# Multi-layer image network with Strassen-style matrix products and state-space scan

A Trainium2 kernel in Tile, and a series of changes to it. Each change is traced through the code, then its result is given.

The kernel runs an image network in layers, and its large channel products `W1` in the layer `l1` and `WX` and `WR` in `l2` are split into seven block products per group by `multiply`, with operand sets built by `b_sets`. In `l2` the `WX` product feeds a convolution and token rows stored in DRAM; the `WR` product is cut into 112 units that run partly in the drain loop and partly beside the token scan. `put2b` copies a PSUM bank into an `rg` tile on ScalarE, `add2b` adds a second bank on VectorE and lists the tile in `silus`, and `activate` applies Silu and stores it to `res_d`. Tracked tile accesses supply the semaphores, and `tc.manual_schedule` keeps the listed engines in the order of the code. Pool meanwhile gathers and scatters tokens and forms the weight sums for later products.

## The inputs

The reference program's inputs, by name, type and shape:

~~~text
x: float32 [1, 1024, 64, 64]
L0_conv_log_A: float32 [64]
L0_conv_dt_w: float32 [1, 64]
L0_conv_dt_b: float32 [1]
L0_conv_ln_w: float32 [64, 64]
L0_conv_ln_b: float32 [64, 64]
L1_conv_weight: float32 [1024, 1024]
L1_conv_bias: float32 [1024, 1]
L2_conv_in_proj_w: float32 [3072, 1024]
L2_conv_in_proj_b: float32 [3072]
L2_conv_dw_w: float32 [1024, 1, 3]
L2_conv_dw_b: float32 [1024]
L2_conv_dbc_w: float32 [34, 1024]
L2_conv_dbc_b: float32 [34]
L2_conv_A_log: float32 [2, 8]
L2_conv_Dparam: float32 [2]
L2_conv_mobius: float32 [2, 4]
L2_conv_out_proj_w: float32 [1024, 1024]
L2_conv_out_proj_b: float32 [1024]
L3_conv_weight: float32 [1024, 1024]
L3_conv_bias: float32 [1024, 1]
~~~

## The kernel

This version passes the check below. Parts that the changes do not touch are left out, as marked.

~~~python
from contextlib import ExitStack
import numpy as np
import concourse.bass as bass
import concourse.tile as tile
from concourse import mybir
from concourse._compat import with_exitstack
F32 = mybir.dt.float32
BF16 = mybir.dt.bfloat16
I32 = mybir.dt.int32
AF = mybir.ActivationFunctionType
ALU = mybir.AluOpType
AX = mybir.AxisListType
PSUM = bass.MemoryType.PSUM
DRAM = bass.MemoryType.DRAM
P = 128
C = 1024
HW = 64
N = HW * HW
CT = C // P
NB = 8
FB = N // NB
TPB = FB // P
NT = N // P
R = FB // HW
HEADS, S, DH = 2, 8, 512
NF = 1 + 2 * S
OI = 3 * C // P
FAR = 1e30
LC = P // HEADS
LT = LC - S
NK = -(-N // LT)
NF2 = 3 * HEADS * S
HS = HEADS * S
BW = 64 + NF2
MW = 66
NSPEC = HEADS * S + 1
W1, WX, WR, WG, WO, W3 = range(6)
NW = 3
KH = CT // 2
OG = 2
NG = KH // OG
NP = NB // 2
QB = FB // 2
QO = OG * P
SIDES = {"P1": (0, "b11"), "P2": (1, "b21"), "P6": (4, "t2"), "P7": (5, "t3"), "P5": (3, "t1"),
         "P4": (2, "t4"), "P3": (6, "b22")}
ORDER_A = ["P1", "P2", "P6", "P7", "P5", "P4", "P3"]
ORDER_B = ["P1", "P3", "P2", "P6", "P7", "P5", "P4"]
HN = N // 2
T0 = HN // P
TR = HW // 2
TW = HW // T0
CH = 2
NPIECE = T0 // 4
_PAR = [("b1", CT), ("bin", OI), ("dww", 3 * CT), ("dwb", CT), ("bout", CT), ("b3", CT),
        ("logA", 2), ("lnw", NT), ("lnb", NT), ("dtw", T0), ("dtb", 1),
        ("Alog", S), ("D", 1), ("mob", 4 * HEADS), ("dbcb", HEADS * NF)]
_CST = [("ident", P), ("fold", LC), ("same", P), ("upto", LC), ("far", LC), ("eye", LC), ("eye8", S),
# ... lines 59 to 66 left out
PAR, NPAR = _columns(_PAR)
CST, NCST = _columns(_CST)
@with_exitstack
def tile_net(ctx: ExitStack, tc: tile.TileContext, x, par_d, cst_d, w_d, w2_d, dbcw_d, out):
    nc = tc.nc
    const = ctx.enter_context(tc.tile_pool(name="const", bufs=1))
    psum = ctx.enter_context(tc.tile_pool(name="psum", bufs=2, space=PSUM))
    gemm = [None]
    def ps_tp(name):
        return psum.tile([P, FB], F32, tag="tp", name=name)
    dram = ctx.enter_context(tc.tile_pool(name="dram", bufs=1, space=DRAM))
    def ps_tile(tag, bufs, name):
        pool = psum if tag == "tp" else phase[0]
        return pool.tile([P, FB], F32, tag=tag, bufs=bufs, name=name)
    x0_d, x1_d, x2_d = (dram.tile([C, N], F32, name=f"x{i}_d") for i in range(3))
    s_d = [[[dram.tile([P, KH * OG * P], F32, name=f"s{m}_{g}_{i}_d") for i in range(4)]
            for g in range(NG)] for m in range(NW)]
    s2_d = {m: dram.tile([7, 7, P, 2 * QO], F32, name=f"s2_{m}_d") for m in (WG, WO, W3)}
    res_d = dram.tile([C, N], F32, name="res_d")
    tok_d = dram.tile([HEADS * N + NSPEC, DH + NF2], F32, name="tok_d")
    y_d = dram.tile([HEADS * N + P * NK, DH], F32, name="y_d")
    perm_d = dram.tile([HEADS * N, 1], I32, name="perm_d")
    cst = const.tile([P, NCST], F32, name="cst")
    nc.sync.dma_start(cst, cst_d)
    par = const.tile([P, NPAR], F32, name="par")
    nc.sync.dma_start(par, par_d)
    ident = cst[:, CST["ident"]]
    def pcol(name, i, rows=P):
        at = PAR[name].start + i
        return par[:rows, at : at + 1]
    X = [None] * NB
    places = [2, 3, 0, 1]
    def load(nb, d):
        at = places.pop(0)
        places.append(at)
        X[nb] = image[:, :, at * FB : (at + 1) * FB]
        nc.sync.dma_start(X[nb], d[:, nb * FB : (nb + 1) * FB].rearrange("(ct p) n -> p ct n", p=P))
    def save(nb, d):
        nc.scalar.dma_start(d[:, nb * FB : (nb + 1) * FB].rearrange("(ct p) n -> p ct n", p=P), X[nb])
    small = ctx.enter_context(tc.tile_pool(name="small", bufs=2))
    images = ExitStack()
    xpool = images.enter_context(tc.tile_pool(name="xres", bufs=1))
    image = xpool.tile([P, CT, HN], F32, name="image")
    E_ = mybir.EngineType
    stats = const.tile([P, CT, NB, 6], F32, name="stats")
    def take_stats(nb, ct):
        return nc.vector.bn_stats(stats[:, ct, nb, :], X[nb][:, ct, :])
    eps5 = const.tile([P, 1], F32, name="eps5")
    nc.vector.memset(eps5, 1e-5)
    exp_ln = nc.scalar.preload_act_table_set("natural_log_exp_and_others")
    def finish_of(steps):
        while True:
            try:
# ... lines 120 to 122 left out
    def rsqrt(v, n, name, rows=P):
        r = small.tile([P, CT], F32, tag="rs_r", name=f"{name}_r")[:rows, :n]
        t = small.tile([P, CT], F32, tag="rs_t", name=f"{name}_t")[:rows, :n]
# ... lines 126 to 132 left out
    def moments(name, ct0=0, n=CT):
        mv = small.tile([P, 2, CT], F32, tag="gn_mv", name=f"{name}_mv")
        for ct in range(n):
            nc.vector.bn_aggr(mv[:, :, ct], stats[:, ct0 + ct].rearrange("p a b -> p (a b)"))
        return mv[:, 0, :n], mv[:, 1, :n]
    def group_norm(name):
        return finish_of(norm_steps(name, *moments(name)))
    def norm_steps(name, mean, var, n=CT, layernorm=False):
        def tile_(what):
            return small.tile([P, CT], F32, tag=f"gn_{what}", name=f"{name}_{what}")[:, :n]
# ... lines 143 to 163 left out
    src = const.tile([P, NK], I32, name="src")
    dst_ = const.tile([P, NK], I32, name="dst")
    nc.vector.tensor_copy(src, cst[:, CST["from"]].to_broadcast([P, NK]))
    nc.vector.tensor_copy(dst_, cst[:, CST["to"]])
    diag = const.tile([P, LC], F32, name="diag")
    nc.vector.tensor_scalar(diag, cst[:, CST["eye"]], pcol("D", 0), None, ALU.mult)
    with tc.tile_pool(name="spec", bufs=1) as sp:
        rows = sp.tile([NSPEC, DH + NF2], F32, name="spec")
# ... lines 172 to 174 left out
    lines = [const.tile([HEADS * NT, 2, P], F32, name=f"lines{i}") for i in range(2)]
    turned_ = [const.tile([P, 2, HEADS * NT], F32, name=f"turned{i}") for i in range(2)]
    swap = [const.tile([P, 2, P // 2], F32, name=f"swap{i}") for i in range(2)]
    order_i = const.tile([HEADS * NT, P], I32, name="order_i")
    nc.gpsimd.iota(order_i, pattern=[[1, P]], base=0, channel_multiplier=P)
    def make_scores():
        gx, gy = cst[:, CST["gx"]], cst[:, CST["gy"]]
        m4 = par[:, PAR["mob"]].rearrange("p (h i) -> p h i", h=HEADS)
        det = small.tile([P, 2, HEADS], F32, tag="mb_det", name="mb_det")
        for i in range(2):
            nc.vector.tensor_tensor(det[:, i], m4[:, :, i], m4[:, :, 3 - i], ALU.mult)
        dd = small.tile([P, HEADS], F32, tag="mb_d", name="mb_d")
# ... lines 187 to 190 left out
        ms = small.tile([P, HEADS, 4], F32, tag="mb_ms", name="mb_ms")
        nc.vector.tensor_tensor(ms, m4, rs.unsqueeze(2).to_broadcast([P, HEADS, 4]), ALU.mult)
        def t(name):
            return small.tile([P, HEADS, NT], F32, tag=f"mb_{name}", name=f"mb_{name}", bufs=1)
        def tt(out, a, b, op):
            nc.vector.tensor_tensor(out, a, b, op)
        def m(i):
            return ms[:, :, i : i + 1].to_broadcast([P, HEADS, NT])
# ... lines 199 to 231 left out
            def two(x):
                v = x.rearrange("p (u s l) -> p u s l", s=2, l=2 ** bit)
                return v[:, :, 0], v[:, :, 1]
# ... lines 235 to 241 left out
            def like(x):
                return x.rearrange("p (u l) -> p u l", l=2 ** bit)
# ... lines 244 to 254 left out
        def negate(v):
            eng.tensor_scalar(v, v, -1.0, None, ALU.mult)
# ... lines 257 to 302 left out
    def sort_on(quiet, n=2):
        for _ in range(n):
            was = coming[0]
            if was is None or (was == "compare" and not quiet):
                return
            coming[0] = next(order, None)
            if "turn" in (was, coming[0]):
                return
    def pause(n, first=None):
        yield first
        for _ in range(n - 1):
            yield
    def sum_weights(m, pool, dma, parts=2, lag=(0, 0)):
        half = KH * OG * P // parts
        for g, at in ((g, slice(i * half, (i + 1) * half)) for g in range(NG) for i in range(parts)):
            def t(name, src=None):
                w = pool.tile([P, half], F32, tag=f"s_{name}", name=f"s{m}_{g}_{name}_{at.start}", bufs=1)
                if src is not None:
                    dma.dma_start(w, src)
                return w
            a = [t(f"a{i}", w_d[m, g, i][:, at]) for i in range(4)]
            yield from pause(1 + lag[0])
            s3 = t("s3")
            nc.gpsimd.tensor_tensor(s3, a[0], a[2], ALU.subtract)
            nc.gpsimd.tensor_tensor(a[2], a[2], a[3], ALU.add)
            nc.gpsimd.tensor_tensor(a[0], a[2], a[0], ALU.subtract)
            nc.gpsimd.tensor_tensor(a[1], a[1], a[0], ALU.subtract)
            yield from pause(1 + lag[1], True)
            for d, w in zip(s_d[m][g], (a[2], a[0], s3, a[1])):
                dma.dma_start(d[:, at], w)
            yield
    def sum_weights2(m, pool, dma, width=P, lag=(0, 0)):
        eng = nc.gpsimd
        def sub(out, a, b):
            eng.tensor_tensor(out, a, b, ALU.subtract)
        for c in range(2 * QO // width):
            at = slice(c * width, (c + 1) * width)
            w = pool.tile([P, 7, 4, width], F32, tag="s2", name=f"s2_{m}_{c}", bufs=1)
            for i, block in ((0, 0), (1, 1), (2, 3), (5, 2)):
                dma.dma_start(w[:, i], w2_d[m - NW, 4 * block : 4 * block + 4, :, at].rearrange("j p e -> p j e"))
            yield from pause(1 + lag[0])
            eng.tensor_tensor(w[:, 3], w[:, 5], w[:, 2], ALU.add)
            sub(w[:, 5], w[:, 0], w[:, 5])
            sub(w[:, 4], w[:, 3], w[:, 0])
            sub(w[:, 6], w[:, 1], w[:, 4])
            if lag[1] is not None:
                yield from pause(1 + lag[1], True)
            for j, block in enumerate((0, 1, 3)):
                dma.dma_start(s2_d[m][3:, j, :, at].rearrange("i p e -> p i e"), w[:, 3:, block])
            if lag[1] is None:
                yield True
            a11, a12, a21, a22 = (w[:, :, j] for j in range(4))
            eng.tensor_tensor(a22, a21, a22, ALU.add)
            sub(a21, a11, a21)
            sub(a11, a22, a11)
            sub(a12, a12, a11)
            if lag[1] is not None:
                yield from pause(1 + lag[1], True)
            for j, v in ((3, a22), (4, a11), (5, a21), (6, a12)):
                dma.dma_start(s2_d[m][:, j, :, at].rearrange("i p e -> p i e"), v)
            yield
    mean0 = const.tile([P, CT], F32, name="mean0")
    sum0 = const.tile([P, CT, 2 * NPIECE], F32, name="sum0")
    sq0 = const.tile([P, CT, 2 * NPIECE], F32, name="sq0")
    with tc.issue_after(exp_ln.ins), tc.tile_pool(name="l0x", bufs=2) as lx, \
            tc.tile_pool(name="l0x2", bufs=1) as lx2, \
            tc.tile_pool(name="wsum0", bufs=1, side="right") as wsum0, \
            tc.tile_pool(name="l0", bufs=2) as l0, tc.tile_pool(name="ps0", bufs=2, space=PSUM) as ps0, \
            tc.manual_schedule(engines={E_.DVE, E_.Activation, E_.Pool, E_.PE, E_.SP}):
        NU, NI = CT // CH * 2, CT // CH * 2 * NPIECE
        low = {}
        def half(u):
            c, h = divmod(u, 2)
            return image[:, c * CH : (c + 1) * CH, :] if h else low[c]
        def bring(u):
            c, h = divmod(u, 2)
            if h == 0:
                low[c] = (lx if c in (1, 2) else lx2).tile([P, CH, HN], F32, tag="low", name=f"low{c}")
            nc.sync.dma_start(half(u), x[c * CH * P : (c + 1) * CH * P, h * HN : (h + 1) * HN].rearrange(
                "(ct p) n -> p ct n", p=P))
        def keep(c):
            return nc.sync.dma_start(x0_d[c * CH * P : (c + 1) * CH * P, :HN].rearrange(
                "(ct p) n -> p ct n", p=P), low[c])
        for u in (0, 1, 2, 3, 4, 5, 7):
            bring(u)
        negA0 = const.tile([P, 2], F32, name="negA0")
        nc.scalar.activation(negA0, par[:, PAR["logA"]], AF.Exp)
        nc.vector.tensor_scalar_mul(negA0, negA0, -1.0)
        negA = const.tile([P, S], F32, name="negA")
        nc.scalar.activation(negA, par[:, PAR["Alog"]], AF.Exp)
        nc.vector.tensor_scalar_mul(negA, negA, -1.0)
        dtm = l0.tile([P, T0, P], F32, name="dtm", bufs=1)
        for t in range(T0):
            nc.gpsimd.tensor_scalar(dtm[:, t, :], cst[:, CST["row"]], pcol("dtw", t), None, ALU.mult)
        carry = l0.tile([P, 2, T0], F32, name="carry", bufs=1)
        nc.vector.memset(sum0, 0.0)
        nc.vector.memset(sq0, 0.0)
        nmean0 = l0.tile([P, CT], F32, name="nmean0", bufs=1)
# ... lines 401 to 414 left out
        def normalize(n):
# ... lines 416 to 418 left out
            xn[n] = l0.tile([P, 2, TR, HW // 4], F32, tag=f"xn{k}", name=f"xn{n}")
            part = half(u)[:, k, :].rearrange("p (r a g w) -> p a g r w", r=TR, a=2, g=2)[:, q]
            nc.scalar.activation(xn[n], part, AF.Identity, bias=bias[:, k : k + 1], scale=scale[:, k : k + 1])
        def tile_in(u, t, k):
            v = xn[4 * u + CH * (t // 8) + k].rearrange("p g r w -> p (g r w)")
            return v.rearrange("p (g b j) -> p g j b", g=2, j=4)[:, t // 4 % 2, t % 4]
        def turn_in(i, share):
            u, g = divmod(i, NPIECE)
            XT[i] = l0.tile([P, 4, CH * P], F32, tag="xt", name=f"xt{i}", bufs=10)
# ... lines 428 to 441 left out
        def row_dt(i):
            u, g = divmod(i, NPIECE)
            if g == 0:
                PD[u] = ps0.tile([P, FB], F32, tag="pd", name=f"pd{u}")
# ... lines 446 to 448 left out
        def decay(u, step):
            if step == 0:
                e = l0.tile([P, CH * P], F32, tag="e", name=f"e{u}", bufs=1)
                m = l0.tile([P, CH * P], F32, tag="m", name=f"m{u}", bufs=1)
# ... lines 453 to 461 left out
            else:
                A[u] = ps0.tile([P, FB], F32, tag="a", name=f"a{u}")
# ... lines 464 to 477 left out
        def turn_back(i):
            PB[i] = []
            for k in range(CH):
                pb = ps0.tile([P, 4, P], F32, tag="pb", name=f"pb{i}_{k}")
# ... lines 482 to 493 left out
        def squares(u, j, g=None):
# ... lines 495 to 497 left out
            junk = l0.tile([P, HN // 2], BF16, tag="junk", name=f"junk{u}_{j}_{g}", bufs=1)
# ... lines 499 to 506 left out
        LEAD = 7
# ... lines 508 to 586 left out
        mean1 = const.tile([P, CT], F32, name="mean1")
        var1 = const.tile([P, CT], F32, name="var1")
        off = l0.tile([P, CT], F32, name="off", bufs=1)
# ... lines 590 to 598 left out
    wpool = one_step.enter_context(tc.tile_pool(name="wts", bufs=5, reuse_waits="tile"))
    gemm.append(one_step.enter_context(tc.tile_pool(name="gemm", bufs=2, space=PSUM)))
    bpool = one_step.enter_context(tc.tile_pool(name="bsets", bufs=KH, reuse_waits="tile"))
    turn_ = [0]
    def b_tile(name, k, pair):
        return bpool.tile([P, FB], F32, tag=name, name=f"{name}_{pair}_{k}")
    def b_sets(B, make, first=False, eng=None):
        def plain(name, row, col):
            B[name] = []
            for k in range(KH):
                t = b_tile(name, k, B["name"])
                make(t, row * KH + k, col)
                B[name].append(t)
        def comb(name, one, two, ks, eng):
            if name not in B:
                B[name] = [b_tile(name, k, B["name"]) for k in range(KH)]
            for k in ks:
                eng.tensor_tensor(B[name][k], B[one][k], B[two][k], ALU.subtract)
        slow = nc.vector if first else eng or nc.gpsimd
        plain("b21", 1, 0)
        yield
        plain("b11", 0, 0)
        yield
        plain("b22", 1, 1)
        yield
        plain("t1", 0, 1)
        comb("t1", "t1", "b11", range(KH), nc.vector)
        yield
        comb("t2", "b22", "t1", range(KH), slow)
        yield
        for name, one, two in (("t3", "t2", "b11"), ("t4", "b21", "t2")):
            for ks in ((0, 1), (2, 3)):
                comb(name, one, two, ks, eng or nc.gpsimd)
                yield
    def weights(m, g, i):
        w = wpool.tile([P, KH, OG * P], F32, tag="w", name=f"w{m}_{g}_{i}")
# ... lines 635 to 638 left out
    def multiply(m, B, put, add, fine=False):
        for g in range(NG):
            one, two = ("A", "B") if turn_[0] == 0 else ("B", "A")
            turn_[0] ^= 1
            def banks(tag, what):
                return [gemm[-1].tile([P, FB], F32, tag=tag, name=f"mm{what}_{m}_{B['name']}_{g}_{i}")
                        for i in range(OG)]
            def product(to, i, name, fresh):
                w = weights(m, g, i)
                for o in range(OG):
                    for k in range(KH):
                        nc.tensor.matmul(to[o], w[:, k, o * P : (o + 1) * P], B[name][k],
                                         start=(fresh and k == 0), stop=(k == KH - 1),
                                         skip_group_check=True)
                    if fine and o == 0:
                        yield True
            def out(fn, row, col, ps):
                for o in range(OG):
                    fn(row * KH + g * OG + o, col, ps[o])
            b = banks(two, 2)
            yield from product(b, 1, "b21", True)
            out(put, 0, 0, b)
            yield
            a = banks(one, 1)
            yield from product(a, 0, "b11", True)
            out(add, 0, 0, a)
            yield
            b = banks(two, 3)
            yield from product(b, 6, "b22", True)
            out(put, 0, 1, b)
            yield
            yield from product(a, 4, "t2", False)
            out(put, 1, 0, a)
            yield
            b = banks(two, 7)
            yield from product(b, 5, "t3", True)
            out(put, 1, 1, b)
            yield
            yield from product(a, 3, "t1", False)
            out(add, 0, 1, a)
            out(add, 1, 1, a)
            yield
            yield from product(b, 2, "t4", False)
            out(add, 1, 0, b)
            yield
    last_B = [None]
    def run(pairs, mats, make, put, add, before=None, after=None, last_eng=None, fine=False, tell=False, B=None):
        def sets(i):
            B = {"name": f"{mats[0]}_{pairs[i]}"}
            def steps():
                if before is not None:
                    before(pairs[i])
                yield from b_sets(B, lambda t, ct, col: make(t, ct, 2 * pairs[i] + col), first=(i == 0),
                                  eng=last_eng if i == len(pairs) - 1 else None)
            return B, steps()
        if B is None:
            B, steps = sets(0)
            for _ in range(5):
                next(steps)
        else:
            steps = iter(())
        for i, pair in enumerate(pairs):
            late = steps
            nxt, steps = sets(i + 1) if i + 1 < len(pairs) else (None, iter(()))
            left = 7 * NG * len(mats)
            for m in mats:
                for half in multiply(m, B, lambda o, c, ps: put(m, o, 2 * pair + c, ps),
                                     lambda o, c, ps: add(m, o, 2 * pair + c, ps), fine):
                    if half:
                        yield True
                        continue
                    if tell:
                        yield False
                    left -= 1
                    next(steps if left < 5 else late, None)
                    yield
            if after is not None:
                after(pair)
            last_B[0], B = B, nxt
    def normed(norm):
        scale, bias = norm
        def make(t, ct, nb, eng=[0]):
            sc, bi = scale[:, ct : ct + 1], bias[:, ct : ct + 1]
            nc.scalar.activation(t, X[nb][:, ct, :], AF.Identity, bias=bi, scale=sc)
        return make
    def pointwise(name, m, bias_name, order, src, dst):
        norm = finish_of(norm_steps(f"gn{name}", mean1, var1))
        def before(pair):
            for nb in (2 * pair, 2 * pair + 1):
                if X[nb] is None:
                    load(nb, src)
        def put(m, o, nb, ps):
            part = X[nb][:, o, :]
            nc.vector.scalar_tensor_tensor(part, ps, pcol(bias_name, o), part, ALU.add, ALU.add)
        def add(m, o, nb, ps):
            part = X[nb][:, o, :]
            nc.vector.tensor_tensor(part, ps, part, ALU.add)
            take_stats(nb, o)
        def after(pair):
            for nb in (2 * pair, 2 * pair + 1):
                save(nb, dst)
        yield from run(order, [m], normed(norm), put, add, before, after)
    sum_pool = tc.tile_pool(name="sums", bufs=1, side="right")
    sum1 = sum_pool.__enter__()
    def forget(pairs):
        for pair in pairs:
            X[2 * pair] = X[2 * pair + 1] = None
    EARLY, LATE = [0, 1], [2, 3]
    forget(EARLY)
    order = sort_work()
    coming[0] = next(order)
    sums = (busy for f in (sum_weights(WR, sum1, nc.scalar, lag=(1, 1)),
                               sum_weights2(WG, sum1, nc.scalar, lag=(1, 1))) for busy in f)
    with tc.manual_schedule(engines={E_.DVE, E_.PE, E_.Pool, E_.Activation}):
        for i, _ in enumerate(pointwise("l1", W1, "b1", [3, 2] + EARLY, x0_d, x1_d)):
            busy = next(sums, None) if i % 14 < 13 else None
            sort_on(not busy and 3 < i % 14 < 13)
        for _ in sums:
            pass
    sum_pool.__exit__(None, None, None)
    norm2 = group_norm("gn2")
    def before2(pair):
        for nb in (2 * pair, 2 * pair + 1):
            if X[nb] is None:
                load(nb, x1_d)
    rg_pool = tc.tile_pool(name="l2r", bufs=2)
    rg_pools = [rg_pool.__enter__()]
    part, silus = {}, []
    def put2b(m, o, nb, ps):
        part[o, nb] = rg_pools[-1].tile([P, FB], F32, tag="rg", name=f"rg{o}_{nb}")
        nc.scalar.copy(part[o, nb], ps)
    def add2b(m, o, nb, ps):
        r = part.pop((o, nb))
        nc.vector.tensor_tensor(r, ps, r, ALU.add)
        silus.append((o, nb, r))
    def activate(n):
        for o, nb, r in silus[:n]:
            nc.scalar.activation(r, r, AF.Silu, bias=pcol("bin", CT + o))
        for o, nb, r in silus[:n]:
            nc.sync.dma_start(res_d[o * P : (o + 1) * P, nb * FB : (nb + 1) * FB], r)
        del silus[:n]
    with tc.tile_pool(name="l2a", bufs=2) as pa, tc.tile_pool(name="l2a2", bufs=1) as pa2, \
            tc.tile_pool(name="ps2a", bufs=1, space=PSUM) as psa:
        NV = P + HEADS * NF
        both = pa.tile([P, CT, NV], F32, name="both", bufs=1)
        row = pa2.tile([P, 2 * TPB + 1, HEADS, NF2], F32, name="row", bufs=1)
        carry = pa.tile([P, CT, 2], F32, name="carry", bufs=1)
        end = pa.tile([P, CT], F32, name="end", bufs=1)
        xs, done, accs = {}, {}, {}
        dbcb = par[:, PAR["dbcb"]]
        def tok_rows(t0, q, n, c0, h):
            return tok_d[h * N + t0 : h * N + t0 + q * P, c0 : c0 + n].rearrange("(q p) c -> p q c", p=P)
        def conv(o, nb):
# ... lines 792 to 794 left out
            cv = psa.tile([P, FB], F32, tag="cv", name=f"cvp{n}", bufs=2)
            if side == 1:
                nc.vector.tensor_copy(carry[:, o, :], xo[:, 2 * FB :])
            at = side * FB
            nc.scalar.activation(cv, xo[:, at : at + FB], AF.Identity, bias=pcol("dwb", o),
                                 scale=pcol("dww", 3 * o))
            for t in (1, 2):
                nc.vector.scalar_tensor_tensor(cv, xo[:, at + t : at + t + FB], pcol("dww", 3 * o + t), cv,
                                               ALU.mult, ALU.add)
            if nb == NB - 1:
                e = end[:, o : o + 1]
                nc.vector.tensor_scalar(e, xo[:, 2 * FB : 2 * FB + 1], pcol("dww", 3 * o), pcol("dwb", o),
                                        ALU.mult, ALU.add)
                nc.vector.scalar_tensor_tensor(e, xo[:, 2 * FB + 1 :], pcol("dww", 3 * o + 1), e,
                                               ALU.mult, ALU.add)
            return o, nb, cv
        def turn(o, nb, cv):
# ... lines 812 to 815 left out
            xt = pa.tile([P, TPB, NV], F32, tag="xt", name=f"l2xt{n}", bufs=3)
# ... lines 817 to 822 left out
            if pair not in accs:
                accs[pair] = pa.tile([P, 2 * TPB + 1, HEADS * NF], F32, tag="acc", name=f"acc{pair}", bufs=2)
# ... lines 825 to 834 left out
        def put2a(m, o, nb, ps):
            pair, side = divmod(nb, 2)
            if side == 0:
                xs[o] = pa.tile([P, 2 + 2 * FB], F32, tag="xs", name=f"xs{o}_{pair}", bufs=4)
# ... lines 839 to 843 left out
        CONVS = 2
# ... lines 845 to 857 left out
        def follow():
            made = [conv(*c) for c in due]
            for c in due3:
                turn(*c)
            due3[:] = due2
            due2[:] = []
            for o, nb, ps in made:
                cv = pa.tile([P, FB], F32, tag="cv", name=f"cv{o}_{nb}", bufs=4)
                nc.scalar.activation(cv, ps, AF.Silu)
                due2.append((o, nb, cv))
            due[:] = ready[:CONVS]
            del ready[:CONVS]
        def finish(pair):
            n = 2 * TPB
            yield
            acc = accs[pair].rearrange("p b (h f) -> p b h f", h=HEADS)
            if pair == NP - 1:
                nc.vector.memset(acc[:, n], 0.0)
                nc.scalar.activation(end, end, AF.Silu)
                pe = ps_tp("end_pt")
                nc.tensor.transpose(pe[:CT, :P], end, ident)
                et = pa.tile([CT, P], F32, name="end_t", bufs=1)
                nc.scalar.copy(et, pe[:CT, :P])
                for h in range(HEADS):
                    nc.sync.dma_start(tok_d[h * N + N - 1 : h * N + N, :DH].rearrange("a (b c) -> (a b) c", c=P),
                                      et[h * KH : (h + 1) * KH, :])
                pz = ps_tp("end_dbc")
                for o in range(CT):
                    nc.tensor.matmul(pz[:1, : HEADS * NF], end[:, o : o + 1], both[:, o, P:], start=(o == 0), stop=(o == CT - 1))
                nc.vector.tensor_tensor(accs[pair][:1, n], pz[:1, : HEADS * NF], dbcb[:1], ALU.add)
                n += 1
            def t(name):
                w = pa.tile([P, 2 * TPB + 1, HEADS], F32, tag=f"sp_{name}", name=f"sp_{name}{pair}", bufs=1)
                return w[:, :n]
            f = acc[:, :n]
            v, m, e, u, d = t("v"), t("m"), t("e"), t("u"), t("d")
            nc.vector.tensor_copy(v, f[:, :, :, 0])
            nc.vector.tensor_scalar(m, v, 0.0, None, ALU.max)
            nc.scalar.activation(e, v, AF.Abs)
            nc.scalar.activation(e, e, AF.Exp, scale=-1.0)
            nc.vector.tensor_scalar(u, e, 1.0, None, ALU.add)
            nc.vector.tensor_scalar(d, u, -1.0, None, ALU.add)
            nc.vector.tensor_tensor(d, e, d, ALU.subtract)
            nc.vector.reciprocal(v, u)
            nc.vector.tensor_tensor(d, d, v, ALU.mult)
            nc.scalar.activation(u, u, AF.Ln)
            nc.vector.tensor_tensor(u, u, d, ALU.add)
            nc.vector.tensor_tensor(u, u, m, ALU.add)
            nc.vector.tensor_copy(row[:, :n, :, HS], u)
            t0 = pair * 2 * FB - 1
            for h in range(HEADS):
                nc.vector.tensor_tensor(row[:, :n, h, h * S : (h + 1) * S], f[:, :, h, 1 : 1 + S],
                                        u[:, :, h].unsqueeze(2).to_broadcast([P, n, S]), ALU.mult)
                c0 = (2 * HEADS + h) * S
                nc.vector.tensor_copy(row[:, :n, h, c0 : c0 + S], f[:, :, h, 1 + S :])
                if pair == 0:
                    nc.sync.dma_start(tok_d[h * N : h * N + P - 1, DH:], row[1:, 0, h, :])
                    nc.sync.dma_start(tok_rows(t0 + P, 2 * TPB - 1, NF2, DH, h), row[:, 1 : 2 * TPB, h, :])
                else:
                    nc.sync.dma_start(tok_rows(t0, 2 * TPB, NF2, DH, h), row[:, : 2 * TPB, h, :])
                if n > 2 * TPB:
                    nc.sync.dma_start(tok_d[h * N + N - 1 : h * N + N, DH:], row[:1, 2 * TPB, h, :])
        forget(LATE)
        with tc.manual_schedule(engines={E_.DVE, E_.PE, E_.Pool, E_.Activation}):
            nc.sync.dma_start(both[:, :, P:], dbcw_d)
            nc.gpsimd.tensor_copy(both[:, :, :P], ident.unsqueeze(1).to_broadcast([P, CT, P]))
            nc.gpsimd.memset(row, 0.0)
            ends, i = iter(()), -1
            for half in run(EARLY + LATE, [WX], normed(norm2), put2a, add2a, before2,
                            last_eng=nc.vector, fine=True, tell=True):
                if half:
                    if due3:
                        turn(*due3.pop(0))
                elif half is False:
                    follow()
                if half is not None:
                    continue
                i += 1
                if i > 14 and i % 14 == 4:
                    ends = finish(i // 14 - 1)
                next(ends, None)
                sort_on(3 < i % 14 < 13 or i > 44)
            while coming[0] is not None:
                sort_on(True)
            forget(EARLY)
            units = run([3, 2] + EARLY, [WR], normed(norm2), put2b, add2b, before2, fine=True, B=last_B[0])
            total, first, given = NP * 2 * NG * 7, 11, 0
            def next_units(upto):
                nonlocal given
                if given < upto:
                    given += 1
                    next(units, None)
            while ready or due or due2 or due3:
                follow()
                for _ in range(2):
                    next_units(6)
                activate(len(silus))
            for _ in finish(NP - 1):
                pass
    with tc.tile_pool(name="l2r2", bufs=8) as prg, tc.tile_pool(name="l2g", bufs=5) as pgat, tc.tile_pool(name="l2b", bufs=2) as pb, tc.tile_pool(name="l2h", bufs=1) as ph, \
            tc.tile_pool(name="ps2b", bufs=1, space=PSUM) as psb:
        rg_pools.append(prg)
        G2 = [ph.tile([P, P], F32, name=f"G{i}") for i in range(2)]
        B2 = [(ph.tile([MW, P], F32, name=f"bts{i}"), ph.tile([MW, S, LC], F32, name=f"cd{i}"))
              for i in range(2)]
        for g in (*G2, *B2[0], *B2[1]):
            nc.gpsimd.memset(g, 0.0)
        eye8 = cst[: HEADS * S, CST["eye8"]]
        turn = cst[:, CST["ident"].start : CST["fold"].stop]
        rows, decay_, steps_ = {}, {}, {}
        def gather(k):
            rows[k] = g = pgat.tile([P, DH + NF2], F32, tag="g", name=f"g{k}")
            nc.gpsimd.indirect_dma_start(
                out=g[:, :], out_offset=None, in_=tok_d[:, :],
                in_offset=bass.IndirectOffsetOnAxis(ap=src[:, k : k + 1], axis=0),
            )
        def step_sums(k):
            steps_[k] = ds = pb.tile([P, LC], F32, tag="ds", name=f"ds{k}")
            nc.scalar.activation(ds, cst[:, CST["upto"]], AF.Identity, scale=rows[k][:, DH + HS : DH + HS + 1])
        def turn_rows(k):
            pr = ps_tp(f"pr{k}")
            R, BC, D = pr[:, :LC], pr[:BW, LC : LC + P + LC], pr[:, 2 * LC + P : 3 * LC + P]
            nc.tensor.matmul(BC, rows[k][:, DH + NF2 - BW :], turn, start=True, stop=True)
            nc.tensor.matmul(R, cst[:, CST["same"]], steps_.pop(k), start=True, stop=True)
            return R, BC, D
        def spread_decay(k, R, BC, D):
            bts, cd = B2[k % 2]
            cts = pb.tile([HS, LC], F32, tag="cts", name=f"cts{k}")
# ... lines 986 to 989 left out
            cj = pb.tile([P, 1], F32, tag="cj", name=f"cj{k}")
            nc.vector.scalar_tensor_tensor(D, R, 1.0, cst[:, CST["eye"]], ALU.mult, ALU.mult,
                                           accum_out=cj)
            nc.vector.scalar_tensor_tensor(D, R, cj, cst[:, CST["far"]], ALU.subtract, ALU.max)
            E = decay_[k] = pb.tile([P, S, LC], F32, tag="E", name=f"E{k}")
            nc.vector.tensor_tensor(E, D.unsqueeze(1).to_broadcast([P, S, LC]),
                                    negA.unsqueeze(2).to_broadcast([P, S, LC]), ALU.mult)
        def cross(k):
            bts, cd = B2[k % 2]
            pg = psb.tile([P, FB], F32, tag="g", name=f"pg{k}")
            nc.tensor.matmul(pg, bts, cd.rearrange("p s t -> p (s t)"), start=True, stop=True)
            return pg
        def weigh(k, pg):
            E = decay_.pop(k)
            Ef = E.rearrange("p s t -> p (s t)")
            nc.vector.tensor_tensor(Ef, Ef, pg, ALU.mult)
            K = pg[:, :LC]
# ... lines 1007 to 1010 left out
        def apply(k):
            py = psb.tile([P, FB], F32, tag="y", name=f"py{k}")
            nc.tensor.matmul(py, G2[k % 2], rows.pop(k)[:, :DH], start=True, stop=True)
            if k + 1 < NK:
                for h in range(HEADS):
                    nc.scalar.copy(rows[k + 1][h * LC : h * LC + S, :DH], py[h * LC : h * LC + S])
            y = pb.tile([P, DH], F32, tag="y", name=f"y{k}")
            nc.scalar.copy(y, py)
            return y
        def scatter(k, y):
            nc.gpsimd.indirect_dma_start(
                out=y_d[:, :], out_offset=bass.IndirectOffsetOnAxis(ap=dst_[:, k : k + 1], axis=0),
                in_=y[:, :], in_offset=None,
            )
        sums = (None for m in (WO, W3) for _ in sum_weights2(m, ph, nc.sync, 64, lag=(1, None)))
        pgs = {}
        with tc.manual_schedule(engines={E_.DVE, E_.PE, E_.Pool, E_.Activation}):
            while given < first:
                next_units(total)
            for k in range(4):
                gather(k)
            step_sums(0)
            for k in range(-1, NK + 1):
                upto = first + (k + 2) * (total - first) // (NK + 2)
                turned = turn_rows(k + 1) if k + 1 < NK else None
                if k > 0:
                    weigh(k - 1, pgs.pop(k - 1))
                if turned is not None:
                    spread_decay(k + 1, *turned)
                if k + 2 < NK:
                    step_sums(k + 2)
                next_units(upto)
                y = apply(k - 1) if k > 0 else None
                if 0 <= k < NK:
                    pgs[k] = cross(k)
                if k + 1 < NK:
                    nc.scalar.activation(decay_[k + 1], decay_[k + 1], AF.Exp)
                if y is not None:
                    scatter(k - 1, y)
                if 3 < k + 4 < NK:
                    gather(k + 4)
                next_units(upto)
                if given // 2 % 14 not in (11, 12):
                    next(sums, None)
                if len(silus) > 3:
                    activate(4)
            while given < total:
                next_units(total)
            next(units, None)
            while silus:
                activate(4)
            for _ in sums:
                pass
    rg_pool.__exit__(None, None, None)
    one_step.close()
    images.close()
    wq = ctx.enter_context(tc.tile_pool(name="wq", bufs=10, reuse_waits="tile"))
    xq = ctx.enter_context(tc.tile_pool(name="xq", bufs=4, reuse_waits="tile"))
    bq = ctx.enter_context(tc.tile_pool(name="bq", bufs=13, reuse_waits="tile"))
    tq = ctx.enter_context(tc.tile_pool(name="tq", bufs=2, reuse_waits="tile"))
    yq = ctx.enter_context(tc.tile_pool(name="yq", bufs=2, reuse_waits="tile"))
    pq = ctx.enter_context(tc.tile_pool(name="pq", bufs=2, space=PSUM))
    JOB, HALVES = 49, {"C": (0, 0), "Q": (1, 1), "V": (1, 0)}
    def two_steps(jobs, norm, src_d):
# ... lines 1075 to 1078 left out
        def then(slot, f):
            at.setdefault(slot, []).append(f)
        def tile_of(j, name):
            if (j, name) not in held:
                held[j, name] = bq.tile([P, KH, FB], F32, tag="b", name=f"q{name}_{jobs[j][1]}_{jobs[j][2]}")
            return held[j, name]
        def piece(t, row, col):
            return t[:, 2 * row : 2 * row + 2, col * QB : (col + 1) * QB]
        def rows_of(d, row, nb, k0=0, n=KH):
            r0 = (row * KH + k0) * P
            return d[r0 : r0 + n * P, nb * FB : (nb + 1) * FB].rearrange("(k p) n -> p k n", p=P)
        def fetch(d, pair, row, col, key):
            held[key] = t = xq.tile([P, KH, FB], F32, tag="x", name="x" + "_".join(map(str, key)))
            nc.scalar.dma_start(t, rows_of(d, row, 2 * pair + col))
        def less(eng, to, a, b):
            eng.tensor_tensor(to, a, b, ALU.subtract)
        def fill(j, name, row, col, k):
            ct = row * KH + k
            nc.scalar.activation(tile_of(j, name)[:, k], held[j, "x", name][:, k], AF.Identity,
                                 bias=norm[1][:, ct : ct + 1], scale=norm[0][:, ct : ct + 1])
        def comb(j, to, a, b, k):
            less(nc.vector, tile_of(j, to)[:, k], tile_of(j, a)[:, k], tile_of(j, b)[:, k])
        def inner_sum(j, name, i):
# ... lines 1102 to 1106 left out
            inner[j, name, t] = tq.tile([P, 2, QB], F32, tag=t, name=f"{t}_{name}_{jobs[j][1]}_{jobs[j][2]}")
# ... lines 1108 to 1123 left out
        def load_y(j, name, row, col):
            held[j, "y", name] = t = yq.tile([P, TPB, DH], F32, tag="y", name=f"yq{jobs[j][2]}_{name}")
# ... lines 1126 to 1128 left out
        def quarter_stats(t, row, nb, k):
            nc.vector.bn_stats(stats[:, row * KH + k, nb, :], t[:, k])
# ... lines 1131 to 1135 left out
            def on(slot, f, *a):
                then(s0 + slot, lambda: f(*a))
# ... lines 1138 to 1153 left out
            def alias(to, old):
                held[j, to] = tile_of(j, old)
# ... lines 1156 to 1161 left out
            def add_in(eng, to, a, row, col):
                x, y = piece(tile_of(j, to), row, col), piece(tile_of(j, a), row, col)
                eng.tensor_tensor(x, x, y, ALU.add)
# ... lines 1165 to 1181 left out
                def hand_over():
                    for new, old in (("b11", "C"), ("b21", "V"), ("b12", "Z"), ("b22", "Q")):
                        held[j + 1, new] = tile_of(j, old)
# ... lines 1185 to 1218 left out
                def take_image(name=name, nb=nb, row=row, k=0):
                    nc.gpsimd.dma_start(tile_of(j, name)[:, k : k + 2], rows_of(x1_d, row, nb, k, 2), accum_op=ALU.add)
                def keep(name=name, nb=nb, row=row):
                    nc.scalar.dma_start(rows_of(x2_d, row, nb), tile_of(j, name))
# ... lines 1223 to 1249 left out
        def product(j, outer, name):
            _, m, pair = jobs[j]
            (a, block), (b, operand) = SIDES[outer], SIDES[name]
            w = wq.tile([P, 2, QO], F32, tag="w", name=f"wq{m}_{pair}_{outer}{name}")
            if a < 3 and b < 3:
                d = w2_d[m - NW, 4 * (0, 1, 3)[a] + (0, 1, 3)[b]]
            else:
                d = s2_d[m][a, b]
            nc.sync.dma_start(w, d.rearrange("p (k o) -> p k o", k=2))
            rhs = inner[j, block, operand]
            new = name in ("P1", "P2", "P3", "P7")
            tag = {"P1": "a", "P6": "a", "P5": "a", "P7": "b7", "P4": "b7"}.get(name, "b23")
            if new:
                bank[j, outer, tag] = pq.tile([P, OG, QB], F32, tag=tag, name=f"q{m}_{pair}_{outer}{name}")
            ps = bank[j, outer, tag]
            for o in range(OG):
                for k in range(2):
                    nc.tensor.matmul(ps[:, o, :], w[:, k, o * P : (o + 1) * P], rhs[:, k, :],
                                     start=(new and o == 0 and k == 0), stop=(k == 1), skip_group_check=True)
            for kind, row, col in {"P1": [("put", 0, 0)], "P2": [("add", 0, 0)], "P6": [("put", 1, 0)],
                                   "P7": [("put", 1, 1)], "P5": [("put", 0, 1), ("add", 1, 1)],
                                   "P4": [("add", 1, 0)], "P3": [("add", 0, 1)]}[name]:
                emit(j, outer, kind, row, col, ps)
# ... lines 1273 to 1298 left out
def _constants():
# ... lines 1300 to 1310 left out
    c[: HEADS * S, CST["eye8"]] = np.tile(np.eye(S), (HEADS, 1))
# ... lines 1312 to 1321 left out
    c[:, CST["gx"]] = np.tile(lin, HW).reshape(NT, P).T
    c[:, CST["gy"]] = np.repeat(lin, HW).reshape(NT, P).T
    return c
_OUT = (1, C, HW, HW)
def kernel(**inputs):
# ... lines 1327 to 1329 left out
    def cols(a):
        return a.reshape(-1, P).T
    def rows(a):
        return np.broadcast_to(a.reshape(1, -1), (P, a.size))
# ... lines 1334 to 1340 left out
    def pixels(a):
        return a.reshape(2, TR, 4, 4, 4).transpose(1, 3, 0, 2, 4).reshape(P, 2 * T0)
# ... lines 1343 to 1345 left out
    par[:, PAR["dtw"]] = np.tile(g["L0_conv_dt_w"].reshape(4, TW, 4).transpose(1, 0, 2).reshape(TW, T0), (TR, 1))
# ... lines 1347 to 1351 left out
    def halves(w):
        v = w.reshape(2, NG, OG * P, 2, KH, P)
        return v.transpose(1, 0, 3, 5, 4, 2).reshape(NG, 4, P, KH * OG * P)
    def quarters(w):
        v = w.reshape(2, 2, QO, 2, 2, 2, P)
        return v.transpose(0, 3, 1, 4, 6, 5, 2).reshape(16, P, 2 * QO)
# ... lines 1358 to 1368 left out
    args = [nc.dram_tensor(k, v.shape, F32, kind="ExternalInput").ap() for k, v in arrays.items()]
    out = nc.dram_tensor("out_0_dram", (C, N), F32, kind="ExternalOutput").ap()
# ... lines 1371 to 1375 left out
~~~

## The check

Each version is built for the chip and then run in the instruction-level simulator with its race detector on. The run must end, and the outputs must be finite and agree with the reference within bounds. A version can fail by a data race (a PSUM bank conflict among them), a semaphore race, a deadlock, NaN or inf, wrong values, a read of memory that it has not written, or a refusal by the build. The simulator fills memory that was never written with NaN and refuses most reads of bytes that still belong to an earlier tile. Tile gives a tile its slot at its first write; tiles of one tag take their slots in the order in which the code first writes them, while other ready work may be reordered; a deadlock over slots is found when the kernel is built.

## Change 1, to the kernel above

~~~diff
--- before.py
+++ after.py
@@ -345,19 +345,15 @@
             sub(w[:, 5], w[:, 0], w[:, 5])
             sub(w[:, 4], w[:, 3], w[:, 0])
             sub(w[:, 6], w[:, 1], w[:, 4])
-            if lag[1] is not None:
-                yield from pause(1 + lag[1], True)
+            yield from pause(1 + lag[1], True)
             for j, block in enumerate((0, 1, 3)):
                 dma.dma_start(s2_d[m][3:, j, :, at].rearrange("i p e -> p i e"), w[:, 3:, block])
-            if lag[1] is None:
-                yield True
             a11, a12, a21, a22 = (w[:, :, j] for j in range(4))
             eng.tensor_tensor(a22, a21, a22, ALU.add)
             sub(a21, a11, a21)
             sub(a11, a22, a11)
             sub(a12, a12, a11)
-            if lag[1] is not None:
-                yield from pause(1 + lag[1], True)
+            yield from pause(1 + lag[1], True)
             for j, v in ((3, a22), (4, a11), (5, a21), (6, a12)):
                 dma.dma_start(s2_d[m][:, j, :, at].rearrange("i p e -> p i e"), v)
             yield
@@ -761,10 +757,11 @@
         for nb in (2 * pair, 2 * pair + 1):
             if X[nb] is None:
                 load(nb, x1_d)
-    rg_pool = tc.tile_pool(name="l2r", bufs=2)
+    rg_pool = tc.tile_pool(name="l2r", bufs=4)
     rg_pools = [rg_pool.__enter__()]
     part, silus = {}, []
     def put2b(m, o, nb, ps):
+        rg_pools.append(rg_pools.pop(0))
         part[o, nb] = rg_pools[-1].tile([P, FB], F32, tag="rg", name=f"rg{o}_{nb}")
         nc.scalar.copy(part[o, nb], ps)
     def add2b(m, o, nb, ps):
@@ -941,7 +938,7 @@
                 sort_on(True)
             forget(EARLY)
             units = run([3, 2] + EARLY, [WR], normed(norm2), put2b, add2b, before2, fine=True, B=last_B[0])
-            total, first, given = NP * 2 * NG * 7, 11, 0
+            total, first, given = NP * 2 * NG * 7, 13, 0
             def next_units(upto):
                 nonlocal given
                 if given < upto:
@@ -950,13 +947,13 @@
             while ready or due or due2 or due3:
                 follow()
                 for _ in range(2):
-                    next_units(6)
+                    next_units(total)
                 activate(len(silus))
             for _ in finish(NP - 1):
                 pass
-    with tc.tile_pool(name="l2r2", bufs=8) as prg, tc.tile_pool(name="l2g", bufs=5) as pgat, tc.tile_pool(name="l2b", bufs=2) as pb, tc.tile_pool(name="l2h", bufs=1) as ph, \
+    with tc.tile_pool(name="l2r2", bufs=6) as prg, tc.tile_pool(name="l2g", bufs=5) as pgat, tc.tile_pool(name="l2b", bufs=2) as pb, tc.tile_pool(name="l2h", bufs=1) as ph, \
             tc.tile_pool(name="ps2b", bufs=1, space=PSUM) as psb:
-        rg_pools.append(prg)
+        rg_pools[:] = [rg_pools[0], prg, prg, rg_pools[0], prg]
         G2 = [ph.tile([P, P], F32, name=f"G{i}") for i in range(2)]
         B2 = [(ph.tile([MW, P], F32, name=f"bts{i}"), ph.tile([MW, S, LC], F32, name=f"cd{i}"))
               for i in range(2)]
@@ -1022,7 +1019,7 @@
                 out=y_d[:, :], out_offset=bass.IndirectOffsetOnAxis(ap=dst_[:, k : k + 1], axis=0),
                 in_=y[:, :], in_offset=None,
             )
-        sums = (None for m in (WO, W3) for _ in sum_weights2(m, ph, nc.sync, 64, lag=(1, None)))
+        sums = (None for m in (WO, W3) for _ in sum_weights2(m, ph, nc.sync, 64))
         pgs = {}
         with tc.manual_schedule(engines={E_.DVE, E_.PE, E_.Pool, E_.Activation}):
             while given < first:
@@ -1050,9 +1047,8 @@
                 if 3 < k + 4 < NK:
                     gather(k + 4)
                 next_units(upto)
-                if given // 2 % 14 not in (11, 12):
-                    next(sums, None)
-                if len(silus) > 3:
+                next(sums, None)
+                if len(silus) > 4 or k > NK - 4:
                     activate(4)
             while given < total:
                 next_units(total)
~~~

The change drops `lag`'s `None` branches, resizes `l2r` to four slots and `l2r2` to six, rotates `rg_pools` in `put2b`, lifts the drain loop's unit limit, and alters when `activate` and `sums` run. Two things are to be checked: whether the `rg` tiles live in the drain loop fit `l2r`'s four slots, and whether the later `activate(4)` calls release each pool's slots before `put2b` needs them.

With `fine=True` a product costs two units. The last two `WX` products add four blocks and then two, and a block can enter `ready` only after its add, because `conv` reads the finished sum. Each `follow` takes `CONVS = 2`, so at least two blocks remain. They still pass `due`, `due2` and `due3`, so the drain loop runs at least four times: eight units, four products. Blocks (0,6) and (1,6) are put, added and activated; (0,7), (1,7), (4,6) and (5,6) are put. These hold all four slots of `l2r`.

Product five puts (4,7). In the drain loop the list has only `l2r`; after it, `rg_pools.append(rg_pools.pop(0))` brings the new list's first entry, again `l2r`, to the end. The holders enter `silus` only in products six and seven. `tc.manual_schedule` keeps Activation in code order, so the copy into (4,7) waits for a slot, each slot waits for its holder's Silu and store, and each Silu stands behind that copy. Five tiles want four slots, and the circle is closed.

Verdict: it deadlocks.

Result: the version deadlocked.

~~~text
DeadlockException: Deadlock detected!
Tile rg4_7_6647 (needed by I-6648, InstTensorCopy from kernel.py::766) is waiting for a slot of tag 'rg' of pool 'l2r' (bufs=4); all of that tag's slots are held by rg0_7_6518, rg1_7_6520, rg4_6_6554, rg5_6_6556.
Tile s2_4_1_6899 (needed by I-6900, InstDMACopy from kernel.py::342) is waiting for a slot of tag 's2' of pool 'l2h' (bufs=1); all of that tag's slots are held by s2_4_0_6710.
Tile w2_1_5_7041 (needed by I-7042, InstDMACopy from kernel.py::633) is waiting for a slot of tag 'w' of pool 'wts' (bufs=5); all of that tag's slots are held by w2_0_2_6665, w2_1_0_6825, w2_1_1_6739, w2_1_4_6976, w2_1_6_6877.
If the tiles on a line above must be live at the same time, raise bufs= for their tag or give some of them another tag.
  line 1367, in kernel: with tile.TileContext(nc) as tc:
~~~

## Change 2, to the kernel above

~~~diff
--- before.py
+++ after.py
@@ -761,11 +761,13 @@
         for nb in (2 * pair, 2 * pair + 1):
             if X[nb] is None:
                 load(nb, x1_d)
-    rg_pool = tc.tile_pool(name="l2r", bufs=2)
-    rg_pools = [rg_pool.__enter__()]
-    part, silus = {}, []
+    rg_pool = tc.tile_pool(name="l2r", bufs=4)
+    rg_pools, spare = [rg_pool.__enter__()], [4]
+    part, home, silus = {}, {}, []
     def put2b(m, o, nb, ps):
-        part[o, nb] = rg_pools[-1].tile([P, FB], F32, tag="rg", name=f"rg{o}_{nb}")
+        i = home[o, nb] = spare.index(max(spare))
+        spare[i] -= 1
+        part[o, nb] = rg_pools[i].tile([P, FB], F32, tag="rg", name=f"rg{o}_{nb}")
         nc.scalar.copy(part[o, nb], ps)
     def add2b(m, o, nb, ps):
         r = part.pop((o, nb))
~~~

The change gives `l2r` four slots and has `put2b` choose its pool by the largest count in a new list `spare`, recording the choice in `home`. Two things are to be checked: whether `spare` follows both the freeing of tiles and the appending of `prg` to `rg_pools`, and whether the `rg` tiles live at once fit the slots of the pool that `put2b` selects.

`spare` is created as `[4]`, and the only line that changes it is `spare[i] -= 1`. `activate` adds nothing back, and `rg_pools.append(prg)` lengthens `rg_pools` but not `spare`. With one element, `spare.index(max(spare))` is 0 however far the count has fallen. Every `rg` tile therefore comes from `l2r`, and the eight slots of `l2r2` serve nobody.

The drain loop stops at six units, which are three products: (0,6) and (1,6) are put, added and activated, then (0,7) and (1,7) are put. In the next block `while given < first` issues units 7 to 11 with no `activate` between them. Product four puts (4,6) and (5,6), which fills the four slots, and product five puts (4,7).

The four holders enter `silus` only at units 12 and 14. `tc.manual_schedule` keeps Activation in code order, so the copy into (4,7) waits for a slot, each slot waits for its holder's Silu and store, and each Silu stands behind that copy.

Verdict: it deadlocks.

Result: the version deadlocked.

~~~text
DeadlockException: Deadlock detected!
Tile rg4_7_6647 (needed by I-6648, InstTensorCopy from kernel.py::771) is waiting for a slot of tag 'rg' of pool 'l2r' (bufs=4); all of that tag's slots are held by rg0_7_6518, rg1_7_6520, rg4_6_6631, rg5_6_6633.
Tile s2_4_1_6885 (needed by I-6886, InstDMACopy from kernel.py::342) is waiting for a slot of tag 's2' of pool 'l2h' (bufs=1); all of that tag's slots are held by s2_4_0_6698.
Tile w2_1_4_7021 (needed by I-7022, InstDMACopy from kernel.py::637) is waiting for a slot of tag 'w' of pool 'wts' (bufs=5); all of that tag's slots are held by w2_0_2_6725, w2_0_3_6651, w2_1_0_6863, w2_1_1_6805, w2_1_6_6958.
If the tiles on a line above must be live at the same time, raise bufs= for their tag or give some of them another tag.
  line 1373, in kernel: with tile.TileContext(nc) as tc:
~~~

## Change 3, to the kernel above

~~~diff
--- before.py
+++ after.py
@@ -345,19 +345,15 @@
             sub(w[:, 5], w[:, 0], w[:, 5])
             sub(w[:, 4], w[:, 3], w[:, 0])
             sub(w[:, 6], w[:, 1], w[:, 4])
-            if lag[1] is not None:
-                yield from pause(1 + lag[1], True)
+            yield from pause(1 + lag[1], True)
             for j, block in enumerate((0, 1, 3)):
                 dma.dma_start(s2_d[m][3:, j, :, at].rearrange("i p e -> p i e"), w[:, 3:, block])
-            if lag[1] is None:
-                yield True
             a11, a12, a21, a22 = (w[:, :, j] for j in range(4))
             eng.tensor_tensor(a22, a21, a22, ALU.add)
             sub(a21, a11, a21)
             sub(a11, a22, a11)
             sub(a12, a12, a11)
-            if lag[1] is not None:
-                yield from pause(1 + lag[1], True)
+            yield from pause(1 + lag[1], True)
             for j, v in ((3, a22), (4, a11), (5, a21), (6, a12)):
                 dma.dma_start(s2_d[m][:, j, :, at].rearrange("i p e -> p i e"), v)
             yield
@@ -954,9 +950,9 @@
                 activate(len(silus))
             for _ in finish(NP - 1):
                 pass
-    with tc.tile_pool(name="l2r2", bufs=8) as prg, tc.tile_pool(name="l2g", bufs=5) as pgat, tc.tile_pool(name="l2b", bufs=2) as pb, tc.tile_pool(name="l2h", bufs=1) as ph, \
+    with tc.tile_pool(name="l2r2", bufs=6) as prg, tc.tile_pool(name="l2g", bufs=5) as pgat, tc.tile_pool(name="l2b", bufs=2) as pb, tc.tile_pool(name="l2h", bufs=1) as ph, \
             tc.tile_pool(name="ps2b", bufs=1, space=PSUM) as psb:
-        rg_pools.append(prg)
+        rg_pools[:] = [rg_pools[0], prg, prg, rg_pools[0], prg]
         G2 = [ph.tile([P, P], F32, name=f"G{i}") for i in range(2)]
         B2 = [(ph.tile([MW, P], F32, name=f"bts{i}"), ph.tile([MW, S, LC], F32, name=f"cd{i}"))
               for i in range(2)]
@@ -1022,7 +1018,7 @@
                 out=y_d[:, :], out_offset=bass.IndirectOffsetOnAxis(ap=dst_[:, k : k + 1], axis=0),
                 in_=y[:, :], in_offset=None,
             )
-        sums = (None for m in (WO, W3) for _ in sum_weights2(m, ph, nc.sync, 64, lag=(1, None)))
+        sums = (None for m in (WO, W3) for _ in sum_weights2(m, ph, nc.sync, 64))
         pgs = {}
         with tc.manual_schedule(engines={E_.DVE, E_.PE, E_.Pool, E_.Activation}):
             while given < first:
@@ -1050,8 +1046,7 @@
                 if 3 < k + 4 < NK:
                     gather(k + 4)
                 next_units(upto)
-                if given // 2 % 14 not in (11, 12):
-                    next(sums, None)
+                next(sums, None)
                 if len(silus) > 3:
                     activate(4)
             while given < total:
~~~

The change drops `lag`'s `None` branches, calls `next(sums, None)` every iteration, cuts `l2r2` to six slots and fills `rg_pools` with five entries. Two things are to be checked: whether the `rg` tiles that `rg_pools[-1]` serves fit its slots until `activate(4)` releases them, and whether the stores of `w` to `s2_d` read their blocks before the in-place Pool sums overwrite them.

`put2b` reads `rg_pools[-1]`, which is `prg` in the five-entry list, so after the drain loop every tile comes from `l2r2`. `NK` is 74, so 101 units spread over 76 trips, at most two a trip. Units 8 and 10 put four tiles. Unit 12 makes `silus` four long, and `activate(4)` frees (0,7) and (1,7) in `l2r` and two in `l2r2`. Unit 14 lists the other two, unit 16 puts two more, and unit 18 brings `silus` to four, which empties the pool. Units 20, 22 and 24 put six before unit 26 frees four, and the pattern repeats every 14 units. The peak is six for six slots, and each freeing Silu precedes the copy that reuses its slot.

The stores of `w[:, 3:, block]` are issued before `eng.tensor_tensor(a22, a21, a22, ALU.add)`, on the same tile `w`. The tracked reads make the in-place writes wait for the completion of the stores of the blocks that they overwrite; `pause` only puts other work between. Four steps for 16 chunks make 64, within 76 trips.

Verdict: it passes the check.

Result: the version passed the check.

## Change 4, on top of change 3

~~~diff
--- before.py
+++ after.py
@@ -950,9 +950,9 @@
                 activate(len(silus))
             for _ in finish(NP - 1):
                 pass
-    with tc.tile_pool(name="l2r2", bufs=6) as prg, tc.tile_pool(name="l2g", bufs=5) as pgat, tc.tile_pool(name="l2b", bufs=2) as pb, tc.tile_pool(name="l2h", bufs=1) as ph, \
+    with tc.tile_pool(name="l2r2", bufs=5) as prg, tc.tile_pool(name="l2g", bufs=5) as pgat, tc.tile_pool(name="l2b", bufs=2) as pb, tc.tile_pool(name="l2h", bufs=1) as ph, \
             tc.tile_pool(name="ps2b", bufs=1, space=PSUM) as psb:
-        rg_pools[:] = [rg_pools[0], prg, prg, rg_pools[0], prg]
+        rg_pools.append(prg)
         G2 = [ph.tile([P, P], F32, name=f"G{i}") for i in range(2)]
         B2 = [(ph.tile([MW, P], F32, name=f"bts{i}"), ph.tile([MW, S, LC], F32, name=f"cd{i}"))
               for i in range(2)]
~~~

The change cuts `l2r2` from six slots to five and replaces the five-entry `rg_pools` list with a plain `rg_pools.append(prg)`. Two things are to be checked: whether `put2b` takes its tiles from the intended pool through `rg_pools[-1]`, and whether the most `rg` tiles held between `put2b` and `activate(4)` fit five slots in the Activation queue's order.

`rg_pools` holds `l2r` when `rg_pools.append(prg)` runs, so `rg_pools[-1]` is `prg`, and every later tile comes from `l2r2`. The pool chosen is the intended one.

Units 8 and 10 put four tiles in it. `activate(4)` after unit 12 frees two of them, unit 16 puts two, and `activate(4)` after unit 18, at k = 4, leaves the pool empty. Then come three puts with no Silu between: unit 20 puts (2,7) and (3,7), unit 22 puts (6,6) and (7,6), and unit 24, at k = 8, puts (6,7) and (7,7). That is six tiles for five slots, and the last copy, into (7,7), finds none free.

The five holders enter `silus` at units 26 and 28, so `len(silus) > 3` first holds again at k = 10. `tc.manual_schedule` keeps Activation in code order: the copy waits for a slot, a slot waits for a holder's Silu and its store, and every such Silu stands behind the copy. The circle closes.

Verdict: it deadlocks.

Result: the version deadlocked.

~~~text
DeadlockException: Deadlock detected!
Tile s2_4_3_7335 (needed by I-7336, InstDMACopy from kernel.py::342) is waiting for a slot of tag 's2' of pool 'l2h' (bufs=1); all of that tag's slots are held by s2_4_2_7101.
Tile rg7_7_7154 (needed by I-7155, InstTensorCopy from kernel.py::765) is waiting for a slot of tag 'rg' of pool 'l2r2' (bufs=5); all of that tag's slots are held by rg2_7_6988, rg3_7_6990, rg6_6_7073, rg6_7_7152, rg7_6_7075.
Tile w2_0_4_7620 (needed by I-7621, InstDMACopy from kernel.py::633) is waiting for a slot of tag 'w' of pool 'wts' (bufs=5); all of that tag's slots are held by w2_0_0_7461, w2_0_1_7360, w2_0_6_7523, w2_1_2_7299, w2_1_3_7186.
If the tiles on a line above must be live at the same time, raise bufs= for their tag or give some of them another tag.
  line 1366, in kernel: with tile.TileContext(nc) as tc:
~~~

## Change 5, to the kernel above

This one passes the check and is taken as given; later changes start from it.

~~~diff
--- before.py
+++ after.py
@@ -964,6 +964,12 @@
             nc.gpsimd.memset(g, 0.0)
         eye8 = cst[: HEADS * S, CST["eye8"]]
         turn = cst[:, CST["ident"].start : CST["fold"].stop]
+        def activate(n):
+            for o, nb, r in silus[:n]:
+                nc.scalar.activation(r, r, AF.Silu, bias=pcol("bin", CT + o))
+            for o, nb, r in silus[:n]:
+                nc.sync.dma_start(res_d[o * P : (o + 1) * P, nb * FB : (nb + 1) * FB], r)
+            del silus[:n]
         rows, decay_, steps_ = {}, {}, {}
         def gather(k):
             rows[k] = g = pgat.tile([P, DH + NF2], F32, tag="g", name=f"g{k}")
~~~

## Change 6, on top of change 5

~~~diff
--- before.py
+++ after.py
@@ -356,8 +356,7 @@
             sub(a21, a11, a21)
             sub(a11, a22, a11)
             sub(a12, a12, a11)
-            if lag[1] is not None:
-                yield from pause(1 + lag[1], True)
+            yield from pause(1 + lag[1], True)
             for j, v in ((3, a22), (4, a11), (5, a21), (6, a12)):
                 dma.dma_start(s2_d[m][:, j, :, at].rearrange("i p e -> p i e"), v)
             yield
@@ -714,7 +713,7 @@
                     yield
             if after is not None:
                 after(pair)
-            last_B[0], B = B, nxt
+            B = nxt
     def normed(norm):
         scale, bias = norm
         def make(t, ct, nb, eng=[0]):
@@ -761,22 +760,6 @@
         for nb in (2 * pair, 2 * pair + 1):
             if X[nb] is None:
                 load(nb, x1_d)
-    rg_pool = tc.tile_pool(name="l2r", bufs=2)
-    rg_pools = [rg_pool.__enter__()]
-    part, silus = {}, []
-    def put2b(m, o, nb, ps):
-        part[o, nb] = rg_pools[-1].tile([P, FB], F32, tag="rg", name=f"rg{o}_{nb}")
-        nc.scalar.copy(part[o, nb], ps)
-    def add2b(m, o, nb, ps):
-        r = part.pop((o, nb))
-        nc.vector.tensor_tensor(r, ps, r, ALU.add)
-        silus.append((o, nb, r))
-    def activate(n):
-        for o, nb, r in silus[:n]:
-            nc.scalar.activation(r, r, AF.Silu, bias=pcol("bin", CT + o))
-        for o, nb, r in silus[:n]:
-            nc.sync.dma_start(res_d[o * P : (o + 1) * P, nb * FB : (nb + 1) * FB], r)
-        del silus[:n]
     with tc.tile_pool(name="l2a", bufs=2) as pa, tc.tile_pool(name="l2a2", bufs=1) as pa2, \
             tc.tile_pool(name="ps2a", bufs=1, space=PSUM) as psa:
         NV = P + HEADS * NF
@@ -939,24 +922,12 @@
                 sort_on(3 < i % 14 < 13 or i > 44)
             while coming[0] is not None:
                 sort_on(True)
-            forget(EARLY)
-            units = run([3, 2] + EARLY, [WR], normed(norm2), put2b, add2b, before2, fine=True, B=last_B[0])
-            total, first, given = NP * 2 * NG * 7, 11, 0
-            def next_units(upto):
-                nonlocal given
-                if given < upto:
-                    given += 1
-                    next(units, None)
             while ready or due or due2 or due3:
                 follow()
-                for _ in range(2):
-                    next_units(6)
-                activate(len(silus))
             for _ in finish(NP - 1):
                 pass
-    with tc.tile_pool(name="l2r2", bufs=8) as prg, tc.tile_pool(name="l2g", bufs=5) as pgat, tc.tile_pool(name="l2b", bufs=2) as pb, tc.tile_pool(name="l2h", bufs=1) as ph, \
+    with tc.tile_pool(name="l2r", bufs=9) as prg, tc.tile_pool(name="l2g", bufs=5) as pgat, tc.tile_pool(name="l2b", bufs=2) as pb, tc.tile_pool(name="l2h", bufs=1) as ph, \
             tc.tile_pool(name="ps2b", bufs=1, space=PSUM) as psb:
-        rg_pools.append(prg)
         G2 = [ph.tile([P, P], F32, name=f"G{i}") for i in range(2)]
         B2 = [(ph.tile([MW, P], F32, name=f"bts{i}"), ph.tile([MW, S, LC], F32, name=f"cd{i}"))
               for i in range(2)]
@@ -964,6 +935,14 @@
             nc.gpsimd.memset(g, 0.0)
         eye8 = cst[: HEADS * S, CST["eye8"]]
         turn = cst[:, CST["ident"].start : CST["fold"].stop]
+        part, silus = {}, []
+        def put2b(m, o, nb, ps):
+            part[o, nb] = prg.tile([P, FB], F32, tag="rg", name=f"rg{o}_{nb}")
+            nc.scalar.copy(part[o, nb], ps)
+        def add2b(m, o, nb, ps):
+            r = part.pop((o, nb))
+            nc.vector.tensor_tensor(r, ps, r, ALU.add)
+            silus.append((o, nb, r))
         def activate(n):
             for o, nb, r in silus[:n]:
                 nc.scalar.activation(r, r, AF.Silu, bias=pcol("bin", CT + o))
@@ -1028,11 +1007,19 @@
                 out=y_d[:, :], out_offset=bass.IndirectOffsetOnAxis(ap=dst_[:, k : k + 1], axis=0),
                 in_=y[:, :], in_offset=None,
             )
-        sums = (None for m in (WO, W3) for _ in sum_weights2(m, ph, nc.sync, 64, lag=(1, None)))
+        forget(EARLY)
+        units = run(LATE + EARLY, [WR], normed(norm2), put2b, add2b, before2, fine=True)
+        total, first, given = NP * 2 * NG * 7, 11, 0
+        sums = (None for m in (WO, W3) for _ in sum_weights2(m, ph, nc.sync, 64))
+        def next_units(upto):
+            nonlocal given
+            if given < upto:
+                given += 1
+                next(units, None)
         pgs = {}
         with tc.manual_schedule(engines={E_.DVE, E_.PE, E_.Pool, E_.Activation}):
             while given < first:
-                next_units(total)
+                next_units(first)
             for k in range(4):
                 gather(k)
             step_sums(0)
@@ -1056,9 +1043,8 @@
                 if 3 < k + 4 < NK:
                     gather(k + 4)
                 next_units(upto)
-                if given // 2 % 14 not in (11, 12):
-                    next(sums, None)
-                if len(silus) > 3:
+                next(sums, None)
+                if len(silus) > 4 or k > NK - 4:
                     activate(4)
             while given < total:
                 next_units(total)
@@ -1067,7 +1053,6 @@
                 activate(4)
             for _ in sums:
                 pass
-    rg_pool.__exit__(None, None, None)
     one_step.close()
     images.close()
     wq = ctx.enter_context(tc.tile_pool(name="wq", bufs=10, reuse_waits="tile"))
~~~

The change moves the `WR` units wholly into the second block, with one nine-slot `l2r` pool, freshly built operand sets, pair order `LATE + EARLY`, and new `activate` and `sums` pacing. Two things are to be checked: whether the `rg` tiles live before each `activate(4)` fit nine slots, and whether `X` and `places` hold the right image blocks when each pair's `B` set is made.

All `rg` tiles now come from `prg`, whose nine slots take 18 KiB per partition against 20 KiB for the two pools in the version it starts from. Units 2, 6, 8 and 10 put eight tiles before the k loop. Unit 12 brings `silus` to six, and `activate(4)` leaves four live. Unit 16 makes six; unit 18 brings `silus` to six again, leaving two live. Units 20, 22 and 24 return to eight, and unit 26 frees four. A trip issues at most two units, so each test precedes the next put. The peak of eight fits nine slots, and `k > NK - 4` only frees sooner.

`load` takes `places.pop(0)` and appends it, so the four loads of pairs 2 and 3 in the `WX` run fill four distinct blocks. `forget(EARLY)` clears only `X[0]` to `X[3]`; pairs 2 and 3 need no load. Pair 0 then reloads pair 2's blocks while pair 3 multiplies, and pair 1 takes pair 3's. Each `make` reading the old block was issued earlier, and the load waits for that tracked read.

Verdict: it passes the check.

Result: the version passed the check.
